# A change to a kernel

A Trainium2 kernel in raw Bass. Each change is traced through the code before it is run; then its result is given, and at the end why.

## The inputs

The reference program's inputs, by name, type and shape:

~~~text
L0_attn_hidden_states: float32 [8, 256, 256]
L0_attn_in_proj_w: float32 [4640, 256]
L0_attn_z_bias: float32 [256]
L0_attn_conv_w: float32 [4352, 4]
L0_attn_conv_b: float32 [4352]
L0_attn_D: float32 [32]
L0_attn_out_proj_w: float32 [256, 256]
L0_attn_norm1_w: float32 [256]
L0_attn_norm2_w: float32 [256]
L0_attn_gate_w: float32 [1024, 256]
L0_attn_up_w: float32 [1024, 256]
L0_attn_down_w: float32 [256, 1024]
L0_ffn_W: float32 [256, 256]
L0_ffn_gate_w: float32 [8, 256]
L0_ffn_A: float32 [8, 16, 256]
L0_ffn_B: float32 [8, 256, 16]
L1_attn_Wq: float32 [256, 256]
L1_attn_bq: float32 [256]
L1_attn_Wk: float32 [256, 256]
L1_attn_bk: float32 [256]
L1_attn_Wv: float32 [256, 256]
L1_attn_bv: float32 [256]
L1_attn_Wo: float32 [256, 256]
L1_attn_bo: float32 [256]
L1_ffn_router_w: float32 [64, 256]
L1_ffn_router_bias: float32 [64]
L1_ffn_gate_w: float32 [64, 64, 256]
L1_ffn_up_w: float32 [64, 64, 256]
L1_ffn_down_w: float32 [64, 256, 64]
L1_ffn_sh_gate_w: float32 [2, 256, 256]
L1_ffn_sh_up_w: float32 [2, 256, 256]
L1_ffn_sh_down_w: float32 [2, 256, 256]
~~~

## The kernel

This version passes the check below. Parts that the changes do not touch are left out, as marked.

~~~python
from contextlib import ExitStack
import concourse.bass as bass
from concourse import mybir
ALU = mybir.AluOpType
ACT = mybir.ActivationFunctionType
AX = mybir.AxisListType
F32 = mybir.dt.float32
BF16 = mybir.dt.bfloat16
U32 = mybir.dt.uint32
P = 128
D = 256
DC = D // P
SEQ = 256
TOKENS = 8 * SEQ
GROUP = 512
ROUNDS = TOKENS // GROUP
TILES = GROUP // P
SEQS = GROUP // SEQ
EPS = 1e-5
HEADS = 32
STATE = 64
HEADDIM = D // HEADS
TAPS = 4
# ... lines 24 to 28 left out
FF = 1024
# ... lines 30 to 34 left out
LAG = 5
E1, TOPK, F1, CAP = 64, 4, 64, 32
# ... lines 37 to 42 stand in the diff
    def __init__(self, banks, full, drained):
        self.banks, self.full_sems, self.drained_sems = banks, full, drained
        self.place, self.count, self.bank_of = {}, [0] * len(banks), {}
        self.base = [0] * len(banks)
    def use(self, key, bank, r=0):
        if (key, r) in self.place:
            raise ValueError(f"{key} has its bank already")
        self.place[key, r] = (bank, self.count[bank])
        self.bank_of[key] = bank
        self.count[bank] += 1
# ... lines 53 to 56 left out
    def before(self, key, r):
        b, n = self.place[key, r]
        return self.drained_sems[b], self.base[b] + n + 1
    def full(self, key, r):
        b, n = self.place[key, r]
        return self.full_sems[b], self.base[b] + n + 1
    def drained(self, key, r):
        b, n = self.place[key, r]
        return self.drained_sems[b], self.base[b] + n + 2
    def fills(self, key, r=None):
        return self.full_sems[self.bank_of[key] if r is None else self.place[key, r][0]]
    def drains(self, key, r=None):
        return self.drained_sems[self.bank_of[key] if r is None else self.place[key, r][0]]
class Signal:
    def __init__(self, sem, per):
        self.sem, self.per = sem, per
    def at(self, r, n):
        return r * self.per + n
def sandwich(nc, A, out):
    with ExitStack() as ctx:
        def sb(name, shape, dt=F32):
            return ctx.enter_context(nc.sbuf_tensor(name, shape, dt))
        def sem(name):
            return ctx.enter_context(nc.semaphore(name))
        consts_cast = sem("consts_cast")
        settled = sem("settled")
        def settle(eng):
            eng.sem_inc(settled, 1)
        def signal(name, per):
            return Signal(sem(name), per)
        banks = [ctx.enter_context(nc.psum_tensor(f"bank{i}", [P, 512], F32)) for i in (0, 1)]
        both_cb = [ctx.enter_context(nc.psum_tensor(f"bank{i}_{i + 1}", [P, 2, 512], F32)) for i in (2, 4, 6)]
# ... lines 89 to 95 stand in the diff
        sh_dram = nc.dram_tensor("sh_dram", (TOKENS, D), F32, kind="Internal").ap()
        ident = sb("ident", [P, P])
        ident_bf = sb("ident_bf", [P, P], BF16)
        qkey_mask = sb("qkey_mask", [P, 2 * P], BF16)
        earlier = sb("earlier", [P, P], BF16)
# ... lines 101 to 104 left out
        half = sb("half", [P, TILES])
# ... lines 106 to 116 left out
        w_lb = sb("w_lb", [P, D])
# ... lines 118 to 123 left out
        xin = sb("xin", [P, TILES, D])
        hn = sb("hn", [P, TILES, D])
# ... lines 126 to 128 left out
        h1 = sb("h1", [P, TILES, D])
        cstage = h1[:, :, :].rearrange("p (a t) d -> p a (t d)", a=2)
        x1 = sb("x1", [P, TILES, D])
        tmp = sb("tmp", [P, TILES, D])
        xf = sb("xf", [P, TILES, D])
        stats = sb("stats", [P, TILES, 6])
        mv = sb("mv", [P, TILES, 2])
        ve = sb("ve", [P, TILES])
        rs = sb("rs", [P, TILES])
# ... lines 138 to 143 left out
        sm1 = sb("sm1", [P, TILES])
        sm = sb("sm", [P, TILES])
        hf = sb("hf", [P, FF // P, GROUP])
# ... lines 147 to 169 left out
        ix = sb("ix", [P, TILES, 8], U32)
        ixf0 = sb("ixf0", [P, TILES, 2])
        ixf = sb("ixf", [P, TILES, TOPK])
# ... lines 173 to 185 stand in the diff
        oh0 = sb("oh0", [P, TILES, 2, EXPERTS0])
        wk = sb("wk", [P, TILES, TOPK])
# ... lines 188 to 208 left out
        before = sb("before", [P, TILES + 1, E1], BF16)
# ... lines 210 to 212 left out
        wts = sb("wts", [P, ROUNDS, TILES * TOPK])
# ... lines 214 to 228 left out
        plan = BankPlan(banks, full, drained)
# ... lines 230 to 315 left out
        CREDIT = 16
# ... lines 317 to 357 left out
        top_ready = signal("top_ready", 1)
        top_exp = signal("top_exp", 1)
# ... lines 360 to 366 stand in the diff
        x3_out = sem("x3_out")
        sh_out = sem("sh_out")
        zero_filled = sem("zero_filled")
# ... lines 370 to 372 left out
        EPAIRS = EGROUPS // 2
# ... lines 374 to 376 left out
        ew = pieces(w_in[:, :, :], EG * D) + pieces(x_pad[:, :, :], EG * D) + pieces(w_gu[:, :, :], EG * D) \
# ... lines 378 to 382 left out
        xg = [(xin, hn, xf, x1)[g // 4][:, g % 4, :] for g in range(EGROUPS)]
        xgT = [uT[:, i, :].rearrange("p (g k s) -> p g k s", g=2, k=DC) for i in range(2)]
        small = w_lora[:, :, :].rearrange("p k n -> p (k n)")
        esg = [small[:, i * P:(i + 1) * P].rearrange("p (g f) -> p g f", g=2) for i in range(2)]
        eh = [small[:, (2 + i) * P:(3 + i) * P] for i in range(2)]
# ... lines 388 to 400 stand in the diff
            tail.use(("XG", p), p % 2)
            tail.use(("GU", p), 2 + p % 2)
            tail.use(("HT", p), 4 + p % 2)
            for g in (2 * p, 2 * p + 1):
# ... lines 405 to 436 stand in the diff
            sp.wait_ge(x3_out, 16 * ROUNDS + CREDIT)
            sp.wait_ge(sh_out, 16 * ROUNDS + CREDIT)
# ... lines 439 to 449 stand in the diff
                    pe.wait_ge(xg_in[g], 16)
                pe.wait_ge(*tail.before(("XG", p), 0))
# ... lines 452 to 456 left out
                mm.then_inc(tail.fills(("XG", p)), 1)
            def gate_up(p):
                pe.wait_ge(*tail.drained(("XG", p), 0))
                pe.wait_ge(*tail.before(("GU", p), 0))
                pe.wait_ge(e_in[p], 64)
                for i in range(2):
                    for e in range(EG):
                        rows = slice(CAP * e, CAP * (e + 1))
# ... lines 465 to 467 left out
                mm.then_inc(tail.fills(("GU", p)), 1)
            def turn_hidden(p):
                pe.wait_ge(*tail.drained(("GU", p), 0))
                pe.wait_ge(*tail.before(("HT", p), 0))
                pe.transpose(tail[("HT", p)][:, 0:P], eh[p % 2], ident[:, :]).then_inc(tail.fills(("HT", p)), 1)
            def down(p):
                pe.wait_ge(*tail.drained(("HT", p), 0))
                for g in (2 * p, 2 * p + 1):
                    pe.wait_ge(*tail.before(("YO", g), 0))
                for e in range(EG):
                    rows = slice(CAP * e, CAP * (e + 1))
                    for i in range(2):
# ... lines 480 to 482 left out
                        if e == EG - 1:
                            mm.then_inc(tail.fills(("YO", 2 * p + i)), 1)
            turn(0)
            gate_up(0)
            for p in range(EPAIRS):
                if p + 1 < EPAIRS:
                    turn(p + 1)
                turn_hidden(p)
# ... lines 491 to 507 stand in the diff
                act.activation(xgT[p % 2].rearrange("p g k s -> p (g k s)"), tail[("XG", p)][:, :], ACT.Copy)\
                    .then_inc(tail.drains(("XG", p)), 1)
# ... lines 510 to 513 left out
            def turned_hidden(p):
                act.wait_ge(*tail.full(("HT", p), 0))
                act.activation(ehT[p % 2], tail[("HT", p)][:, 0:P], ACT.Copy).then_inc(tail.drains(("HT", p)), 1)
            turned_tokens(0)
            gate(0)
            for p in range(EPAIRS):
                if p + 1 < EPAIRS:
                    turned_tokens(p + 1)
# ... lines 522 to 547 stand in the diff
                    pool.wait_ge(x3_out, 16 * ROUNDS + CREDIT)
                pool.indirect_dma_start(
                    out=xg[g], out_offset=None, in_=xn_dram,
                    in_offset=bass.IndirectOffsetOnAxis(ap=tidx[:, g:g + 1], axis=0)).then_inc(xg_in[g], 16)
            def scatter(g):
                pool.wait_ge(*tail.drained(("YO", g), 0))
                pool.indirect_dma_start(
# ... lines 555 to 561 stand in the diff
                gather(g)
# ... lines 563 to 573 stand in the diff
                def step(ins):
# ... lines 575 to 585 stand in the diff
                dve.tensor_tensor(eh[p % 2].rearrange("p (g f) -> p g f", g=2), esg[p % 2],
                                  tail[("GU", p)][:, 0:2 * P].rearrange("p (g j) -> p g j", g=2)[:, :, F1:P],
                                  ALU.mult).then_inc(tail.drains(("GU", p)), 1)
            def results(p):
                if p >= 4:
                    dve.wait_ge(y_out[p % 4], 32 * (p // 4))
                for i in range(2):
# ... lines 593 to 635 stand in the diff
        def tok(r, n=GROUP, o=0):
            return slice(r * GROUP + o, r * GROUP + o + n)
        @block.sync
# ... lines 639 to 645 stand in the diff
                              (cstage[:, 1, 0:2 * P], "qkey_mask"),
                              (cstage[:, 0, TRI:512], "earlier"),
                              (row_parts[:, :, :], "row_parts"),
# ... lines 649 to 655 left out
            def load_weights(g):
# ... lines 657 to 663 left out
                if g == 7:
                    sp.dma_start(w_lora[:, :, :], A["w_lora"]).then_inc(w_sem["lora"], 16)
                    sp.dma_start(w_lb[:, :], A["w_lb"]).then_inc(w_sem["lora"], 16)
                if g == 9:
                    sp.dma_start(w_att[:, :, :, :], A["w_att"]).then_inc(w_sem["att"], 16)
                if g == 11:
                    sp.dma_start(att_rows[:, :, :], A["att_rows"].broadcast_to([P, 2, D])).then_inc(w_sem["att"], 16)
# ... lines 671 to 678 left out
            def broadcast_rows(r):
# ... lines 680 to 686 left out
                if r > 1:
                    sp.wait_ge(sh_out, 16 * (r - 1) + CREDIT)
                    settle(sp)
                for g in range(2 * PAIRS):
                    p, b = steps[g]
                    h = head_of(p, 0)
                    if g == 3 and r > 0:
                        store_rows(r - 1)
                        sp.wait_ge(x3_out, 16 * r + CREDIT)
# ... lines 696 to 699 left out
                    sp.dma_start(crow[g % CROWS], cum_dram[h:h + 5:4, b, :].unsqueeze(0)
                                 .broadcast_to([P, 2, TRI])).then_inc(crow_in[g % CROWS], 16)
                    if r == 0:
                        load_weights(g)
                        if g == 15:
                            sp.wait_ge(pads_zero, PADS)
# ... lines 706 to 717 stand in the diff
                             x1[:, :, :]).then_inc(x3_out, 16)
            def store_shared(r):
                for j in range(2):
                    sp.wait_ge(*plan.drained(("SD", j), r))
                    settle(sp)
# ... lines 723 to 729 stand in the diff
                sp.dma_start(xf[:, :, :], A["x"][tok(r + 1), :]
                             .rearrange("(t p) d -> p t d", p=P)).then_inc(x_ahead, 16)
            def next_x(r):
                sp.wait_ge(x_free.sem, x_free.at(r, 2))
                settle(sp)
# ... lines 735 to 802 left out
        def _(pe):
# ... lines 804 to 822 left out
            def shared_hidden(g, j, d):
                for name, o in (("SG", 2 * g * P), ("SU", SHF + 2 * g * P)):
# ... lines 825 to 832 left out
                    mm.then_inc(plan.fills(key, d), 1)
            def shared_down(j, d, tiles=(0, 1)):
                key = ("SD", j)
                if tiles[0] == 0:
                    for g in range(SHF // P // 2):
                        pe.wait_ge(*plan.drained(("SU", (g, j)), d))
                    pe.wait_ge(*plan.before(key, d))
# ... lines 840 to 844 left out
                if tiles[-1] == 1:
                    mm.then_inc(plan.fills(key, d), 1)
            def positions(d):
                pe.wait_ge(chosen_ready.sem, chosen_ready.at(d, 1))
                pe.wait_ge(*plan.before("pos", d))
                for t in range(TILES):
                    pe.matmul(plan["pos"][:, t * E1:(t + 1) * E1], earlier[:, :], chosen[:, t, :],
                              start=True, stop=False)
                    mm = pe.matmul(plan["pos"][:, t * E1:(t + 1) * E1], ones_bf[:, :], before[:, t, :],
                                   start=False, stop=True)
# ... lines 855 to 864 stand in the diff
            x_cols = [slice(D + c * P, D + (c + 1) * P) for c in range(DC)]
            dt_cols = slice(2 * D, 2 * D + HEADS)
            first_linears(pe, "mix", [("dt", w_in, dt_cols), (("X", 0), w_in, x_cols[0])], 0, -1)
            linear(pe, ("X", 1), w_in, x_cols[1], 0)
            pe.wait_ge(consts_cast, 1)
            for r in range(ROUNDS):
# ... lines 871 to 877 left out
                pe.wait_ge(*plan.before("cumT", r))
# ... lines 879 to 882 left out
                mm.then_inc(plan.fills("cumT"), 1)
# ... lines 884 to 897 left out
                def products(n):
                    p, b, e = uses[n]
                    rows = slice(e * STATE, (e + 1) * STATE)
# ... lines 901 to 906 left out
                def add_y(p, b):
                    pe.wait_ge(*plan.drained(("CB", p, b), r))
                    ns = [2 * step_of[i, b] + e for i in (p - 1, p) for e in range(2)]
                    for i in range(2):
                        for n in ns:
# ... lines 912 to 919 left out
                            else:
                                pe.matmul(y[:, o + P:o + SEQ], x_block(2 * b + 1, q, hq),
                                          s[:, SEQ:TRI], start=False, stop=True,
                                          skip_group_check=True).then_inc(y_added.sem, 1)
# ... lines 924 to 963 left out
                def project_out(c, j):
                    for i in range(2):
                        t = 2 * j + i
                        mm = pe.matmul(plan[("O", j)][:, i * D:(i + 1) * D], yg[:, c, t * P:(t + 1) * P],
                                       w_out[:, c, :], start=c == 0 and i == 0, stop=c == DC - 1,
                                       skip_group_check=True)
# ... lines 970 to 1055 left out
                def scores(n, k):
# ... lines 1057 to 1066 left out
                    if k is not None:
                        bt, ct, et, heads_t = of_pair(k)
                        ot = bt * SEQ
# ... lines 1070 to 1072 left out
                    for half_of_keys in range(2):
                        if n is not None:
                            for i, (h, rows) in enumerate(heads):
                                qh, kh = qT[e][rows, c, o:o + SEQ], kT[e][rows, c, o:o + SEQ]
                                if half_of_keys == 0:
                                    pe.matmul(S[:, i, 0:P], qh[:, 0:P], kh[:, 0:P], start=False, stop=False,
                                              skip_group_check=True)
# ... lines 1080 to 1101 left out
                def add_o(four, parts=(0, 1)):
# ... lines 1103 to 1106 left out
                    for i in parts:
                        for k in (2 * four, 2 * four + 1):
                            b, c, e, heads = of_pair(k)
                            for x, (h, rows) in enumerate(heads):
# ... lines 1111 to 1116 left out
                                else:
                                    mm = pe.matmul(o[:, P:SEQ], v, probs[:, P:SEQ], start=False, stop=True,
                                                   skip_group_check=True)
# ... lines 1120 to 1178 left out
        def _(act):
# ... lines 1180 to 1222 left out
            for r in range(ROUNDS):
                def first_tap(key, dst, j):
                    act.wait_ge(*plan.full(key, r))
                    act.activation(dst, plan[key][:, :], ACT.Identity, bias=conv_b[:, j:j + 1],
                                   scale=conv_w[:, j, TAPS - 1:TAPS]).then_inc(tap0.sem, 1)
# ... lines 1228 to 1260 left out
                def decay(g):
                    p, b = steps[g]
                    for e in range(2):
# ... lines 1264 to 1268 left out
                        act.activation(dec[:, n % 4, 0:SEQ], crow[g % CROWS][:, e, 0:SEQ], ACT.Exp,
                                       bias=cum_tok[:, 2 * b, h:h + 1], scale=-1.0)
                        act.activation(dec[:, n % 4, SEQ:TRI], crow[g % CROWS][:, e, SEQ:TRI], ACT.Exp,
                                       bias=cum_tok[:, 2 * b + 1, h:h + 1], scale=-1.0).then_inc(decayed.sem, 1)
# ... lines 1273 to 1314 left out
                def keep_queries_or_keys(name, c, j):
                    key, cols = (name, c, j), slice(j * HALF, (j + 1) * HALF)
                    act.wait_ge(*plan.full(key, r))
                    for e in range(2):
                        if name == "Q":
                            ins = act.activation(qT[e][:, c, cols], plan.of(key, r)[:, cols], ACT.Identity,
                                                 bias=qbias[:, c, e:e + 1], scale=parity[:, 6 + e:7 + e])
                        else:
                            ins = act.activation(kT[e][:, c, cols], plan.of(key, r)[:, cols], ACT.Identity,
                                                 bias=kbias[:, c, e:e + 1], scale=parity[:, 4 + e:5 + e])
# ... lines 1325 to 1362 left out
        def _(pool):
            def power(n, cols, r):
                pool.wait_ge(var_ready.sem, var_ready.at(r, n))
                pool.tensor_tensor(rs[:, cols], ve[:, cols], half[:, cols], ALU.pow).then_inc(rstd_ready.sem, 1)
            def ahead_power(r, n):
                pool.wait_ge(ahead_var.sem, ahead_var.at(r, n))
                pool.tensor_tensor(rs1[:, :], ve1[:, :], half[:, :], ALU.pow).then_inc(ahead_rstd.sem, 1)
            pool.memset(half[:, :], -0.5).then_inc(pads_zero, 1)
            pool.memset(x_pad[:, :, :], 0.0).then_inc(pads_zero, 1)
            pool.memset(before[:, :, :], 0.0).then_inc(pads_zero, 1)
            pool.memset(table[:, :, :], 0.0).then_inc(pads_zero, 1)
# ... lines 1374 to 1378 left out
            pool.memset(xf[:, :, :], 0.0).then_inc(pads_zero, 1)
            pool.memset(nmax[:, :, :, :], 0.0).then_inc(pads_zero, 1)
            pool.wait_ge(pads_zero, PADS)
# ... lines 1382 to 1394 stand in the diff
            for r in range(ROUNDS):
                for g in range(2 * PAIRS):
                    pool.wait_ge(crow_in[g % CROWS], (r * (2 * PAIRS // CROWS) + g // CROWS) * 16 + 16)
                    settle(pool)
# ... lines 1399 to 1404 left out
                    if g % 2 == 1 and 2 <= p < PAIRS - 1:
# ... lines 1406 to 1409 left out
                        pool.tensor_tensor(x, x, last_product, ALU.add).then_inc(conv_sum.sem, 1)
# ... lines 1411 to 1434 left out
        def _(dve):
# ... lines 1436 to 1488 left out
            count = [0]
            def link(ins):
                count[0] += 1
                ins.then_inc(chain, 1)
                dve.wait_ge(chain, count[0])
# ... lines 1494 to 1582 left out
            def routed_slots(d):
                dve.wait_ge(*plan.full("pos", d))
                dve.tensor_tensor(
                    prod, oh, plan["pos"][:, 0:TILES * E1].rearrange("p (t e) -> p t e", t=TILES)
                    .unsqueeze(2).broadcast_to([P, TILES, TOPK, E1]), ALU.mult).then_inc(plan.drains("pos"), 1)
# ... lines 1588 to 1597 left out
            def routed_top(d):
                link(dve.tensor_reduce(wsum_moe[:, :], lk[:, :, :], AX.X, ALU.max))
                dve.tensor_tensor(lk[:, :, :], lk[:, :, :],
                                  wsum_moe[:, :].unsqueeze(2).broadcast_to([P, TILES, TOPK]),
                                  ALU.subtract).then_inc(top_ready.sem, 1)
            def routed_places(d):
                dve.tensor_tensor(oh_place[:, :, :], place[:, :, :].rearrange("p t k -> p (t k)").unsqueeze(2)
                                  .broadcast_to([P, TILES * TOPK, P]),
                                  iota[:, :].unsqueeze(1).broadcast_to([P, TILES * TOPK, P]),
                                  ALU.is_equal).then_inc(places_ready.sem, 1)
# ... lines 1608 to 1614 stand in the diff
                dve.wait_ge(top_exp.sem, top_exp.at(d, 1))
                link(dve.tensor_reduce(wsum_moe[:, :], wk_moe[:, :, :], AX.X, ALU.add))
                link(dve.reciprocal(wsum_moe[:, :], wsum_moe[:, :]))
                dve.tensor_tensor(wts[:, d, :].rearrange("p (t k) -> p t k", t=TILES),
                                  wk_moe[:, :, :], wsum_moe[:, :].unsqueeze(2).broadcast_to([P, TILES, TOPK]), ALU.mult)
# ... lines 1620 to 1622 left out
            for r in range(ROUNDS):
                norms = [0]
                def ask(variance, cols):
                    norms[0] += 1
                    dve.tensor_scalar(ve[:, cols], variance, EPS, None, ALU.add).then_inc(var_ready.sem, 1)
# ... lines 1628 to 1670 left out
                def tiles(x, cols):
# ... lines 1672 to 1839 left out
                def keep_values(j):
# ... lines 1841 to 1845 left out
                    ins.then_inc(plan.drains(("V", j)), 1)
                def attended(j):
                    dve.wait_ge(*plan.full(("W", j), r))
                    dve.tensor_tensor(h1[:, H[j], :],
                                      plan[("W", j)][:, :].rearrange("p (t d) -> p t d", t=2),
                                      att_rows[:, 1, :].unsqueeze(1).broadcast_to([P, 2, D]),
                                      ALU.add).then_inc(plan.drains(("W", j)), 1)
# ... lines 1853 to 1859 left out
                def routed_moments(j):
                    add_shift(j)
                    moments(tiles(x1, H[j]), H[j])
                    ask(mv[:, H[j], 1], H[j])
                def routed_norm(j):
# ... lines 1865 to 1871 stand in the diff
                    dve.wait_ge(*plan.full(("S", n), r))
                    S = pair_banks(("S", n))
                    col = heads[0][1].start + 16 * (1 - e)
                    for i, cols in enumerate((slice(0, P), slice(P, TRI))):
                        ins = dve.tensor_reduce(nmax[:, n // 4 % 2, i, col:col + 33:32], S[:, :, cols], AX.X,
                                                ALU.max, negate=True)
                    ins.then_inc(plan.drains(("S", n)), 1)
                def keep_maxima(q):
# ... lines 1880 to 1885 left out
                    ins.then_inc(plan.drains(("NM", q)), 1)
                def outputs(f):
# ... lines 1888 to 1891 left out
                    if f == 0 and r > 0:
                        dve.wait_ge(sh_out, 16 * r + CREDIT)
                    flat = tmp[:, e, :]
                    dve.transpose(flat, plan[key][:, 0:SEQ]).then_inc(plan.drains(key), 1)
# ... lines 1896 to 1951 left out
def _layouts(np, i):
# ... lines 1953 to 1961 left out
    low = np.where(q >= k, 0.0, -1e30).astype(f)
    att = [i["L1_attn_" + n] for n in ("Wq", "Wk", "Wv", "Wo")]
    heads = [4 * (4 * (p // 8) + 2 * (p % 2) + e) + p % 8 // 2 for p in range(16) for e in range(2)]
    state = (np.array(heads)[:, None] * 64 + np.arange(64)).ravel()
# ... lines 1966 to 1973 stand in the diff
        "ident": np.eye(128, dtype=f),
        "iota": np.tile(np.arange(128, dtype=f), (128, 1)),
        "parity": np.stack([side * w for w, side in
                            [(1.0, s) for s in (np.arange(128) % 32 < 16, np.arange(128) % 32 >= 16)]
                            + [(1.0, np.arange(128) % 32 == n) for n in (16, 0)]
# ... lines 1979 to 1985 stand in the diff
        "conv_w": np.ascontiguousarray(i["L0_attn_conv_w"][conv_rows].reshape(34, 128, 4).transpose(1, 0, 2)),
        "conv_b": np.ascontiguousarray(i["L0_attn_conv_b"][conv_rows].reshape(34, 128).T),
# ... lines 1988 to 2018 left out
~~~

## The check

Each version is built for the chip and then run in the instruction-level simulator with its race detector on. The run must end, and the outputs must be finite and agree with the reference within bounds. A version can fail by a data race, a semaphore race, a deadlock, NaN or inf, wrong values, a read of memory that it has not written, or a refusal by the build. The simulator fills memory that was never written with NaN and refuses most reads of bytes that still belong to an earlier tile.

## Change 1, to the kernel above

~~~diff
--- before.py
+++ after.py
@@ -37,6 +37,7 @@
 SHF = 512
 SLOTS = E1 * CAP
 NOWHERE = 4 * TOKENS * TOPK
+LANES = P // TOPK
 EG = P // CAP
 EGROUPS = E1 // EG
 class BankPlan:
@@ -89,7 +90,7 @@
         banks += [pair[:, i, :] for pair in both_cb for i in range(2)]
         full = [sem(f"bank_full{i}") for i in range(8)]
         drained = [sem(f"bank_drained{i}") for i in range(8)]
-        xn_dram = nc.dram_tensor("xn_dram", (1 + TOKENS, D), F32, kind="Internal").ap()
+        xn_dram = nc.dram_tensor("xn_dram", (P + TOKENS, D), F32, kind="Internal").ap()
         y_dram = nc.dram_tensor("y_dram", (TOKENS * TOPK, D), F32, kind="Internal").ap()
         cum_dram = nc.dram_tensor("cum_dram", (HEADS, SEQS, TRI), F32, kind="Internal").ap()
         x3_dram = nc.dram_tensor("x3_dram", (TOKENS, D), F32, kind="Internal").ap()
@@ -173,13 +174,12 @@
         group_u = sb("group_u", [P, TILES, TOPK], U32)
         group_f = sb("group_f", [P, TILES, TOPK])
         place = sb("place", [P, TILES, TOPK])
-        row_parts = sb("row_parts", [P, 2, TILES * TOPK])
+        row_parts = sb("row_parts", [P, 3, TILES * TOPK])
         in_group = sb("in_group", [P, TILES * TOPK, EGROUPS])
-        oh_rows = sb("oh_rows", [P, TILES * TOPK, 2, EGROUPS], BF16)
+        oh_rows = sb("oh_rows", [P, TILES * TOPK, 3, EGROUPS], BF16)
         oh_place = yg[:, :, :].rearrange("p c n -> p (c n)").bitcast(BF16).rearrange("p (i q) -> p i q", q=P)
-        table = sb("table", [P, 2, EGROUPS])
+        table = sb("table", [P, 3, EGROUPS])
         row_f = sb("row_f", [P, EGROUPS])
-        row_u = sb("row_u", [P, EGROUPS], U32)
         empty = sb("empty", [P, EGROUPS])
         tidx = sb("tidx", [P, EGROUPS], U32)
         yidx = sb("yidx", [P, EGROUPS], U32)
@@ -360,7 +360,7 @@
         chosen_ready = signal("chosen_ready", 1)
         groups_ready = signal("groups_ready", 1)
         places_ready = signal("places_ready", 1)
-        rows_ready = signal("rows_ready", 2)
+        rows_ready = signal("rows_ready", 3)
         row_chain = signal("row_chain", 1)
         table_chain = sem("table_chain")
         xn_out = sem("xn_out")
@@ -388,13 +388,17 @@
         ehT = [small[:, (4 + i) * P:(5 + i) * P] for i in range(2)]
         yt = [u[:, 2 * i:2 * i + 2, :] for i in range(2)] \
             + [uT_moe[:, i, :].rearrange("p (g d) -> p g d", g=2) for i in range(2)]
-        yk = [hf[:, 2 * s:2 * s + 2, :].rearrange("p a b -> p (a b)").rearrange("p (k d) -> p k d", k=TOPK)
-              for s in range(TILES)]
+        yk = [ew[i].rearrange("p (b d) -> p b d", b=TOPK) for i in range(TOKENS // P)]
+        assert len(yk) <= 3 * (EPAIRS - 2)
         shx = [piece.rearrange("p (a d) -> p a d", a=2)
                for home in (dec[:, :, :], turned_p[:, :, :], xc[:, :, :], sz[:, :, :], yg[:, :, :], w_sgu[:, :, :])
                for piece in pieces(home, 2 * D)]
-        acc = [xin[:, s, :] for s in range(4)]
-        ot = [tmp[:, s, :] for s in range(4)]
+        ot = [tmp[:, s, :] for s in range(4)] + [xin[:, s, :] for s in range(4)]
+        bases = [hn[:, s, :] for s in range(4)]
+        lane_mask, lane_block = w_lb[:, 0:LANES], w_lb[:, LANES:LANES + TOPK]
+        spread = hf[:, 0:4, :].rearrange("p f n -> p (f n)").rearrange("p (t k j) -> p t k j", k=TOPK, j=LANES)
+        stat = [home.rearrange("p a b -> p (a b)").rearrange("p (t b j) -> p t b j", b=TOPK, j=LANES)
+                for home in (h1[:, :, :], hf[:, 6:8, :])]
         tail = BankPlan(banks, full, drained)
         tail.base = plan.count
         for p in range(EPAIRS):
@@ -405,32 +409,38 @@
                 tail.use(("YO", g), 6 + g % 2)
         sums = BankPlan(banks, full, drained)
         sums.base = [n + m for n, m in zip(tail.base, tail.count)]
-        for i in range(TOKENS // P):
-            sums.use(("SUM", i), i % 4)
+        sums.use("lanes", 4)
+        sum_sets = [(2 * q, 2 * q + 1) for q in range(TOKENS // P // 2 - 1)] + [(i,) for i in (TOKENS // P - 2, TOKENS // P - 1)]
+        for q in range(len(sum_sets) - 2):
+            sums.use(("SUM", q), (0, 1, 2, 3, 6, 7, 5)[q])
+        sum_of = {i: sums["lanes" if i >= TOKENS // P - 2 else ("SUM", i // 2)][:, i % 2 * D:(i % 2 + 1) * D] for i in range(TOKENS // P)}
         e_in = [sem(f"e_in{p}") for p in range(EPAIRS)]
         xg_in = [sem(f"xg_in{g}") for g in range(EGROUPS)]
         e_silu = signal("e_silu", EPAIRS)
         y_out = [sem(f"y_out{s}") for s in range(4)]
         tidx_ready = sem("tidx_ready")
         yidx_ready = sem("yidx_ready")
-        yk_in = [sem(f"yk_in{s}") for s in range(TILES)]
+        yk_in = [sem(f"yk_in{i}") for i in range(TOKENS // P)]
         shx_in = [sem(f"shx_in{q}") for q in range(TOKENS // P // 4)]
-        var2 = signal("var2", TOKENS // P)
-        rstd2 = signal("rstd2", TOKENS // P)
-        out_ready = signal("out_ready", TOKENS // P)
-        stored = [sem(f"stored{s}") for s in range(4)]
-        chain2 = signal("dve_chain2", 3 * TOKENS // P)
-        diag = [h1[:, 2 * i:2 * i + 2, :].rearrange("p t (k q) -> p (t k) q", q=P) for i in range(2)]
-        diag_ready = sem("diag_ready")
+        sum_done = sem("sum_done")
+        spread_ready = sem("spread_ready")
+        stat_ready = sem("stat_ready")
+        var2 = sem("var2")
+        rstd2 = sem("rstd2")
+        shift2 = sem("shift2")
+        based = sem("based")
+        out_ready = sem("out_ready")
+        stored = [sem(f"stored{s}") for s in range(len(ot))]
+        chain2 = sem("dve_chain2")
         def load_experts(sp, p):
             for g in (2 * p, 2 * p + 1):
                 sp.dma_start(egu[g], A["w_egu"][:, :, g * EG:(g + 1) * EG, :]).then_inc(e_in[p], 16)
                 rows = slice(g % 2 * F1, g % 2 * F1 + F1)
                 sp.dma_start(edn[p][rows, :, :], A["w_edn"][:, g * EG:(g + 1) * EG, :]).then_inc(e_in[p], 16)
-        def load_results(eng, s, i):
-            eng.dma_start(yk[s].rearrange("p k d -> p (k d)"),
-                          y_dram[i * P * TOPK:(i + 1) * P * TOPK, :].rearrange("(p k) d -> p (k d)", k=TOPK))\
-                              .then_inc(yk_in[s], 16)
+        def load_results(eng, i):
+            eng.dma_start(yk[i].rearrange("p b d -> p (b d)"),
+                          y_dram[i * P * TOPK:(i + 1) * P * TOPK, :].rearrange("(p b) d -> p (b d)", b=TOPK))\
+                              .then_inc(yk_in[i], 16)
         def tail_sync(sp):
             sp.wait_ge(tidx_ready, 1)
             sp.wait_ge(top_ready.sem, top_ready.at(LAST, 1))
@@ -439,11 +449,16 @@
             for i in range(TOKENS // P):
                 for n, sums_dram in enumerate((sh_dram, x3_dram)):
                     sp.dma_start(shx[i][:, n, :], sums_dram[i * P:(i + 1) * P, :]).then_inc(shx_in[i // 4], 16)
+            for s in range(4):
+                sp.wait_ge(y_out[s], 16 * EGROUPS // 4)
+            for i in range(1, TOKENS // P, 2):
+                load_results(sp, i)
             for i in range(TOKENS // P):
-                sp.wait_ge(out_ready.sem, i + 1)
-                sp.dma_start(out[i * P:(i + 1) * P, :], ot[i % 4]).then_inc(stored[i % 4], 16)
-            for s in range(4):
-                sp.wait_ge(stored[s], 16 * (TOKENS // P // 4) + CREDIT)
+                s = i % len(ot)
+                sp.wait_ge(out_ready, i + 1)
+                sp.dma_start(out[i * P:(i + 1) * P, :], ot[s]).then_inc(stored[s], 16)
+            for s in range(len(ot)):
+                sp.wait_ge(stored[s], 16 * (TOKENS // P // len(ot)))
         def tail_tensor(pe):
             def turn(p):
                 for g in (2 * p, 2 * p + 1):
@@ -491,17 +506,28 @@
                 if p + 1 < EPAIRS:
                     gate_up(p + 1)
                 down(p)
-            for i in range(TOKENS // P):
-                s = i % TILES
-                pe.wait_ge(*sums.before(("SUM", i), 0))
-                settle(pe)
-                pe.wait_ge(yk_in[s], 16 * (i // TILES + 1))
-                settle(pe)
-                pe.wait_ge(diag_ready, i + 1)
-                for k in range(TOPK):
-                    mm = pe.matmul(sums[("SUM", i)][:, 0:D], diag[i % 2][:, k, :], yk[s][:, k, :],
-                                   start=k == 0, stop=k == TOPK - 1)
-                mm.then_inc(sums.fills(("SUM", i)), 1)
+            pe.wait_ge(spread_ready, 1)
+            pe.wait_ge(*sums.before("lanes", 0))
+            for t in range(TOKENS // P):
+                mm = pe.matmul(sums["lanes"][:, t * TOPK:(t + 1) * TOPK],
+                               spread[:, t, :, :].rearrange("p k j -> p (k j)"), lane_block, start=True, stop=True)
+            mm.then_inc(sums.fills("lanes"), 1)
+            for q, tiles in enumerate(sum_sets):
+                if q < len(sum_sets) - 2:
+                    pe.wait_ge(*sums.before(("SUM", q), 0))
+                for i in tiles:
+                    acc = sum_of[i]
+                    if i % 4 == 0:
+                        pe.wait_ge(shx_in[i // 4], 128)
+                    pe.matmul(acc, ident[:, :], shx[i][:, 0, :], start=i % 2 == 0, stop=False, skip_group_check=True)
+                    pe.wait_ge(yk_in[i], 16)
+                    if i % (TOKENS // P // 2) == 0:
+                        pe.wait_ge(stat_ready, 1 + i // (TOKENS // P // 2))
+                    for b in range(TOPK):
+                        rows = slice(LANES * b, LANES * (b + 1))
+                        mm = pe.matmul(acc[rows, :], stat[i // 8][:, i % 8, b, :], yk[i][:, b, :],
+                                       start=False, stop=i % 2 == 1, skip_group_check=True)
+                mm.then_inc(sum_done, 1)
         def tail_scalar(act):
             def turned_tokens(p):
                 act.wait_ge(*tail.full(("XG", p), 0))
@@ -522,26 +548,17 @@
                 turned_hidden(p)
                 if p + 1 < EPAIRS:
                     gate(p + 1)
-            def diagonals(i):
-                if i >= 2:
-                    act.wait_ge(*sums.full(("SUM", i - 2), 0))
-                for k in range(TOPK):
-                    w = wts[:, i // TILES, i % TILES * TOPK + k:i % TILES * TOPK + k + 1]
-                    ins = act.activation(diag[i % 2][:, k, :], ident[:, :], ACT.Copy, scale=w)
-                ins.then_inc(diag_ready, 1)
-            diagonals(0)
-            diagonals(1)
             for s in range(4):
                 act.wait_ge(y_out[s], 16 * EGROUPS // 4)
-            for s in range(TILES):
-                load_results(act, s, s)
-            for i in range(TOKENS // P):
-                if i + 2 < TOKENS // P:
-                    diagonals(i + 2)
-                else:
-                    act.wait_ge(*sums.full(("SUM", i), 0))
-                if i + TILES < TOKENS // P:
-                    load_results(act, i % TILES, i + TILES)
+            for i in range(0, TOKENS // P, 2):
+                load_results(act, i)
+            for q, tiles in enumerate(sum_sets):
+                act.wait_ge(shift2, q + 1)
+                for i in tiles:
+                    if i >= len(bases):
+                        act.wait_ge(out_ready, i - len(bases) + 1)
+                    act.activation(bases[i % len(bases)], shx[i][:, 1, :], ACT.Identity,
+                                   bias=sm[:, i % TILES:i % TILES + 1]).then_inc(based, 1)
         def tail_pool(pool):
             def gather(g):
                 if g == 12:
@@ -555,7 +572,7 @@
                     out=y_dram, out_offset=bass.IndirectOffsetOnAxis(ap=yidx[:, g:g + 1], axis=0),
                     in_=yt[g // 2 % 4][:, g % 2, :], in_offset=None, bounds_check=TOKENS * TOPK - 1,
                     oob_is_err=False).then_inc(y_out[g // 2 % 4], 16)
-            pool.wait_ge(xn_out, 16 * ROUNDS + CREDIT)
+            pool.wait_ge(xn_out, 16 * TOPK * ROUNDS + CREDIT)
             pool.wait_ge(zero_filled, ZERO_FILL)
             pool.wait_ge(tidx_ready, 1)
             for g in range(EGROUPS):
@@ -563,11 +580,14 @@
             pool.wait_ge(yidx_ready, 1)
             for g in range(EGROUPS):
                 scatter(g)
-            for i in range(TOKENS // P):
-                s = i % TILES
-                pool.wait_ge(var2.sem, i + 1)
-                pool.tensor_tensor(rs[:, s:s + 1], ve[:, s:s + 1], half[:, 0:1], ALU.pow)\
-                    .then_inc(rstd2.sem, 1)
+            for q, tiles in enumerate(sum_sets):
+                cols = slice(tiles[0] % TILES, tiles[-1] % TILES + 1)
+                pool.wait_ge(var2, q + 1)
+                pool.tensor_tensor(rs[:, cols], ve[:, cols], half[:, cols], ALU.pow).then_inc(rstd2, 1)
+                pool.wait_ge(rstd2, q + 1)
+                if tiles[0] >= TILES:
+                    pool.wait_ge(based, tiles[-1] - TILES + 1)
+                pool.tensor_tensor(sm[:, cols], sm1[:, cols], rs[:, cols], ALU.mult).then_inc(shift2, 1)
         def tail_vector(dve, shared_gate, routed_chosen_logits, routed_top, routed_weights):
             def result_rows():
                 steps = [0]
@@ -575,11 +595,13 @@
                     steps[0] += 1
                     ins.then_inc(table_chain, 1)
                     dve.wait_ge(table_chain, steps[0])
-                step(dve.scalar_tensor_tensor(row_f[:, :], table[:, 0, :], 64.0, table[:, 1, :], ALU.mult, ALU.add))
-                step(dve.tensor_copy(row_u[:, :], row_f[:, :]))
-                dve.tensor_scalar(tidx[:, :], row_u[:, :], 2, None, ALU.logical_shift_right).then_inc(tidx_ready, 1)
-                step(dve.tensor_scalar(empty[:, :], row_f[:, :], 0.0, float(NOWHERE), ALU.is_equal, ALU.mult))
-                dve.scalar_tensor_tensor(yidx[:, :], row_f[:, :], -float(TOPK), empty[:, :], ALU.add, ALU.add)\
+                dve.scalar_tensor_tensor(tidx[:, :], table[:, 0, :], float(P), table[:, 1, :], ALU.mult, ALU.add)\
+                    .then_inc(tidx_ready, 1)
+                step(dve.scalar_tensor_tensor(row_f[:, :], table[:, 0, :], float(P * TOPK), table[:, 1, :],
+                                              ALU.mult, ALU.add))
+                step(dve.tensor_scalar(empty[:, :], table[:, 0, :], 0.0, float(NOWHERE), ALU.is_equal, ALU.mult))
+                step(dve.scalar_tensor_tensor(row_f[:, :], table[:, 2, :], float(P), row_f[:, :], ALU.mult, ALU.add))
+                dve.scalar_tensor_tensor(yidx[:, :], row_f[:, :], -float(P * TOPK), empty[:, :], ALU.add, ALU.add)\
                     .then_inc(yidx_ready, 1)
             def gate(p):
                 dve.wait_ge(e_silu.sem, e_silu.at(0, p + 1))
@@ -593,43 +615,60 @@
                     key = ("YO", 2 * p + i)
                     dve.wait_ge(*tail.full(key, 0))
                     dve.tensor_copy(yt[p % 4][:, i, :], tail[key][:, 0:D]).then_inc(tail.drains(key), 1)
+            count = [0]
+            def link2(ins):
+                count[0] += 1
+                ins.then_inc(chain2, 1)
+                dve.wait_ge(chain2, count[0])
             result_rows()
             for g in range(2):
                 shared_gate(g, 1, g, LAST)
             routed_chosen_logits(LAST)
             routed_top(LAST)
             routed_weights(LAST)
+            link2(dve.tensor_reduce(lane_mask, ident[:, :].rearrange("p (a j) -> p j a", j=LANES), AX.X, ALU.add))
+            link2(dve.tensor_reduce(lane_block, ident[:, :].rearrange("p (b j) -> p b j", j=LANES), AX.X, ALU.add))
             gate(0)
             for p in range(EPAIRS):
                 if p + 1 < EPAIRS:
                     gate(p + 1)
                 results(p)
-            count = [0]
-            def link(ins):
-                count[0] += 1
-                ins.then_inc(chain2.sem, 1)
-                dve.wait_ge(chain2.sem, count[0])
-            def finish(i):
-                s = i % TILES
-                dve.wait_ge(rstd2.sem, i + 1)
-                dve.wait_ge(stored[i % 4], CREDIT + 16 * (i // 4))
-                a = acc[s]
-                link(dve.tensor_scalar(a, a, mv[:, s, 0:1], rs[:, s:s + 1], ALU.subtract, ALU.mult))
-                dve.tensor_tensor(ot[i % 4], shx[i][:, 1, :], a, ALU.add).then_inc(out_ready.sem, 1)
-            for i in range(TOKENS // P):
-                s = i % TILES
-                dve.wait_ge(shx_in[i // 4], 128)
-                dve.wait_ge(*sums.full(("SUM", i), 0))
-                dve.tensor_tensor(acc[s], sums[("SUM", i)][:, 0:D], shx[i][:, 0, :], ALU.add)\
-                    .then_inc(sums.drains(("SUM", i)), 1)
-                dve.wait_ge(*sums.drained(("SUM", i), 0))
-                link(dve.bn_stats(stats[:, s, :], acc[s]))
-                settle(dve)
-                link(dve.bn_aggr(mv[:, s, :], stats[:, s, :]))
-                dve.tensor_scalar(ve[:, s:s + 1], mv[:, s, 1:2], EPS, None, ALU.add).then_inc(var2.sem, 1)
-                if i >= 1:
-                    finish(i - 1)
-            finish(TOKENS // P - 1)
+                if p == 3:
+                    dve.tensor_tensor(spread, wts[:, :, :].rearrange("p r (t k) -> p (r t) k", k=TOPK).unsqueeze(3)
+                                      .broadcast_to([P, TOKENS // P, TOPK, LANES]),
+                                      lane_mask.unsqueeze(1).unsqueeze(1)
+                                      .broadcast_to([P, TOKENS // P, TOPK, LANES]), ALU.mult).then_inc(spread_ready, 1)
+            dve.wait_ge(*sums.full("lanes", 0))
+            for h in range(2):
+                n = TOKENS // P // 2
+                dve.tensor_tensor(stat[h], sums["lanes"][:, h * n * TOPK:(h + 1) * n * TOPK]
+                                  .rearrange("p (t b) -> p t b", b=TOPK).unsqueeze(3).broadcast_to([P, n, TOPK, LANES]),
+                                  lane_mask.unsqueeze(1).unsqueeze(1).broadcast_to([P, n, TOPK, LANES]),
+                                  ALU.mult).then_inc(stat_ready, 1)
+            def finish(q):
+                tiles = sum_sets[q]
+                dve.wait_ge(rstd2, q + 1)
+                for i in tiles:
+                    s = i % len(ot)
+                    if i >= len(ot):
+                        dve.wait_ge(stored[s], 16 * (i // len(ot)))
+                    dve.wait_ge(based, i + 1)
+                    dve.scalar_tensor_tensor(ot[s], sum_of[i], rs[:, i % TILES:i % TILES + 1],
+                                             bases[i % len(bases)], ALU.mult, ALU.add).then_inc(out_ready, 1)
+            for q, tiles in enumerate(sum_sets):
+                cols = slice(tiles[0] % TILES, tiles[-1] % TILES + 1)
+                dve.wait_ge(sum_done, q + 1)
+                for i in tiles:
+                    ins = dve.bn_stats(stats[:, i % TILES, :], sum_of[i])
+                link2(ins)
+                for i in tiles:
+                    ins = dve.bn_aggr(mv[:, i % TILES, :], stats[:, i % TILES, :])
+                link2(ins)
+                dve.tensor_scalar(sm1[:, cols], mv[:, cols, 0], -1.0, None, ALU.mult)
+                dve.tensor_scalar(ve[:, cols], mv[:, cols, 1], EPS, None, ALU.add).then_inc(var2, 1)
+                if q >= 1:
+                    finish(q - 1)
+            finish(len(sum_sets) - 1)
         def head_of(p, e):
             return 4 * (4 * (p // 8) + 2 * (p % 2) + e) + p % 8 // 2
         block = ctx.enter_context(nc.Block())
@@ -639,7 +678,7 @@
         def _(sp):
             for b in drained:
                 sp.sem_inc(b, 1)
-            for free in (x3_out, sh_out, xn_out, *stored):
+            for free in (x3_out, sh_out, xn_out):
                 sp.sem_inc(free, CREDIT)
             sp.dma_start(xin[:, :, :], A["x"][0:GROUP, :].rearrange("(t p) d -> p t d", p=P)).then_inc(x_in, 16)
             for dst, name in ((ident[:, :], "ident"), (iota[:, :], "iota"), (parity[:, :], "parity"),
@@ -706,12 +745,13 @@
                         if g >= 15 and g - 15 < TOKENS * TOPK // GROUP:
                             fill_results(g - 15)
                 if r == 0:
-                    sp.dma_start(xn_dram[0:1, :], xf[0:1, 0, :]).then_inc(zero_filled, 16)
+                    sp.dma_start(xn_dram[0:P, :], xf[:, 0, :]).then_inc(zero_filled, 16)
             def store_rows(r):
                 sp.wait_ge(u_ready.sem, u_ready.at(r, 8))
                 settle(sp)
-                sp.dma_start(xn_dram[tok(r, GROUP, 1), :].rearrange("(t p) d -> p t d", p=P),
-                             xf[:, :, :]).then_inc(xn_out, 16)
+                lanes = xn_dram[tok(r, GROUP, P), :].rearrange("(t j b) d -> b j t d", j=LANES, b=TOPK)
+                for b in range(TOPK):
+                    sp.dma_start(lanes[b], xf[LANES * b:LANES * (b + 1), :, :]).then_inc(xn_out, 16)
                 sp.wait_ge(x3_ready.sem, x3_ready.at(r, 2))
                 settle(sp)
                 sp.dma_start(x3_dram[tok(r), :].rearrange("(t p) d -> p t d", p=P),
@@ -723,7 +763,7 @@
                 sp.dma_start(sh_dram[tok(r), :].rearrange("(t p) d -> p t d", p=P),
                              tmp[:, :, :]).then_inc(sh_out, 16)
             def ahead_x(r):
-                sp.wait_ge(xn_out, 16 * r + CREDIT)
+                sp.wait_ge(xn_out, 16 * TOPK * r + CREDIT)
                 settle(sp)
                 sp.wait_ge(zero_filled, ZERO_FILL)
                 settle(sp)
@@ -855,10 +895,10 @@
                 mm.then_inc(plan.fills("pos"), 1)
             def add_to_table(d):
                 pe.wait_ge(*plan.before("table", d))
-                pe.wait_ge(rows_ready.sem, rows_ready.at(d, 2))
+                pe.wait_ge(rows_ready.sem, rows_ready.at(d, 3))
                 pe.wait_ge(places_ready.sem, places_ready.at(d, 1))
                 for i in range(TILES * TOPK):
-                    mm = pe.matmul(plan["table"][:, 0:2 * EGROUPS], oh_place[:, i, :],
+                    mm = pe.matmul(plan["table"][:, 0:3 * EGROUPS], oh_place[:, i, :],
                                    oh_rows[:, i, :, :].rearrange("p h g -> p (h g)"), start=i == 0,
                                    stop=i == TILES * TOPK - 1)
                 mm.then_inc(plan.fills("table"), 1)
@@ -1382,13 +1422,13 @@
             def spread_rows(d):
                 pool.wait_ge(groups_ready.sem, groups_ready.at(d, 1))
                 settle(pool)
-                for h in range(2):
+                for h in range(3):
                     pool.tensor_tensor(oh_rows[:, :, h, :], in_group[:, :, :], row_parts[:, h, :].unsqueeze(2)
                                        .broadcast_to([P, TILES * TOPK, EGROUPS]), ALU.mult)\
                                            .then_inc(rows_ready.sem, 1)
-                pool.wait_ge(rows_ready.sem, rows_ready.at(d, 2))
+                pool.wait_ge(rows_ready.sem, rows_ready.at(d, 3))
                 settle(pool)
-                pool.tensor_scalar(row_parts[:, 0, :], row_parts[:, 0, :], float(GROUP * TOPK // 64), None, ALU.add)\
+                pool.tensor_scalar(row_parts[:, 0, :], row_parts[:, 0, :], float(TILES), None, ALU.add)\
                     .then_inc(row_chain.sem, 1)
                 pool.wait_ge(row_chain.sem, row_chain.at(d, 1))
                 settle(pool)
@@ -1608,7 +1648,7 @@
             def add_rows(d):
                 dve.wait_ge(*plan.full("table", d))
                 dve.tensor_tensor(table[:, :, :], table[:, :, :],
-                                  plan["table"][:, 0:2 * EGROUPS].rearrange("p (h g) -> p h g", h=2),
+                                  plan["table"][:, 0:3 * EGROUPS].rearrange("p (h g) -> p h g", h=3),
                                   ALU.add).then_inc(plan.drains("table"), 1)
                 dve.wait_ge(*plan.drained("table", d))
             def routed_weights(d):
@@ -1865,7 +1905,7 @@
                     answered()
                     if j == 0:
                         dve.wait_ge(zero_filled, ZERO_FILL)
-                        dve.wait_ge(xn_out, r * 16 + CREDIT)
+                        dve.wait_ge(xn_out, r * 16 * TOPK + CREDIT)
                     normed(tiles(x1, H[j]), xf, H[j]).then_inc(u_ready.sem, 1)
                 def maxima(n):
                     b, c, e, heads = of_pair(n)
@@ -1966,8 +2006,11 @@
     conv_rows = np.concatenate([np.arange(256), 256 + state, 2304 + state])
     pairs = 512 + state.reshape(16, 1, 128) + 2048 * np.arange(2)[None, :, None]
     proj_rows = np.concatenate([np.arange(512), np.arange(4608, 4640), pairs.ravel()])
-    rows = (4 * (128 * np.arange(4)[None, :, None] + np.arange(128)[:, None, None])
-            + np.arange(4)[None, None, :] + 4).reshape(128, 16)
+    lane = np.arange(128)
+    rows = np.zeros((128, 3, 4, 4), f)
+    rows[:, 0] = 1 + np.arange(4)[:, None]
+    rows[:, 1] = (4 * (lane % 32) + lane // 32)[:, None, None]
+    rows[:, 2] = np.arange(4)
     gu = np.concatenate([i["L1_ffn_gate_w"], i["L1_ffn_up_w"]], 1)
     a = {
         "x": np.ascontiguousarray(i["L0_attn_hidden_states"].reshape(-1, 256)),
@@ -1979,7 +2022,7 @@
                             + [(1.0, np.arange(128) % 32 != n) for n in (16, 0)]
                             + [(0.25, s) for s in (np.arange(128) % 32 < 16, np.arange(128) % 32 >= 16)]], 1).astype(f),
         "qkey_mask": np.concatenate([low.T, low.T], 1),
-        "row_parts": np.stack([rows // 64, rows % 64], 1).astype(f),
+        "row_parts": rows.reshape(128, 3, 16),
         "earlier": (k < q).astype(f),
         "chan": channels(i["L0_attn_z_bias"], np.repeat(i["L0_attn_D"], 8), i["L0_attn_norm1_w"],
                          i["L0_attn_norm2_w"], i["L1_attn_bq"], i["L1_attn_bk"]),
~~~

### Trace

1. Hunks in order.
- `LANES = 32`. `xn_dram` gets P leading rows instead of 1.
- `row_parts`, `oh_rows` and `table` go from 2 parts to 3; `row_u` goes.
- `rows_ready` counts 3 per round.
- `yk` moves from `hf` to `ew[0..15]`; `ot` has eight slots (`tmp`, `xin`); `bases` is `hn`; `lane_mask` and `lane_block` lie in `w_lb`; `spread` and `stat` lie in `hf` and `h1`.
- `sums` gets "lanes" in bank 4 and seven pair banks; `sum_sets` and `sum_of` are new.
- New semaphores: `sum_done`, `spread_ready`, `stat_ready`, `shift2`, `based`, 16 `yk_in`, 8 `stored`.
- The sync, tensor, scalar, pool and vector tails are rewritten.
- `store_rows` issues four DMAs, so `xn_out` moves 64 per round. The table matmul is 48 columns wide, and the host layout of `row_parts` changes.

2. Row numbers. For lane p = 32b+j of tile T, `rows` gives part 0 = 1+T (plus `float(TILES)` = 4 per round), part 1 = 4j+b, part 2 = k. `tidx` = 128(1+T)+4j+b. `store_rows` writes lane 32b+j of tile t through "(t j b) d -> b j t d" at P+512r+128t+4j+b, the same row. Round 0, tile 0, lane 33: 128+5 both ways. Round 3, tile 3, lane 127: 2048+127 both ways. An empty place has 0 and reads row 0, written from the zeroed `xf`. The bf16 parts are at most 16, 127 and 3, all exact.

3. `yidx` = 512(1+T)+4j+b+128k-512 = 512T+128k+4j+b. An empty place gives 32768-512 = 32256, above the bound 8191, and is skipped. The last real one is 512*15+384+127 = 8191. The load "(p b) d" puts that row at partition 32k+j, block b. Does the matmul want it there? "lanes" computes the sum over p of `wts[p,t,k]*lane_mask[p,j]*lane_block[p,b]`, which is w(32b+j, k) at partition 32k+j, column 4t+b. `stat` spreads it diagonally over j, so `acc[32b:32b+32]` receives the four choices of each lane. The values agree.

4. `xn_out`. The waits are `16 * TOPK * r + CREDIT` on sync, `r * 16 * TOPK + CREDIT` on vector and `16 * TOPK * ROUNDS + CREDIT` on pool: 16, 80, 144, and 272 at the end. Each asks for every DMA so far, so no partial mixture of increments satisfies one.

5. Table. Three pool products give `rows_ready` 3 per round, and both waits use `at(d, 3)`. The matmul's 3*16 = 48 columns match `add_rows`. In `result_rows`, `row_f` and `empty` are each passed through `step` before their readers. This closes.

6. `yk` over expert weights. Could a load overwrite weights in use? Both load queues first wait for `y_out[s]` = 64 on all four. The scatters wait for `drained(("YO", g))`, which follows `down`, so every weight read is finished. Whether `hf` serves another tail buffer at `p == 3`, when `spread` is written, depends on left-out lines; nothing is concluded.

7. `w_lb`, `h1`, `hn`, `xin`, `tmp`. `lane_mask` is written after the vector engine has waited for LAST's table, and `link2` waits for it before use. `wts` of LAST is written before the `link2` instructions on the same queue, whose completions are awaited. `shx` loads follow the `sh_out` wait on sync, and PE's `shx_in` wait feeds `sum_done`, `var2`, `shift2` and `based`, which orders the reads of `shx` and the overwrite of `tmp`. `shx_in` reaches 4*2*16 = 128.

8. Small statistics. q=0 uses columns 0:2, q=1 uses 2:4, q=2 uses 0:2 again. Vector overwrites `mv`, `sm1` and `ve` at q=2 after `finish(0)`, which waited for `based` 1 and 2, and so for `shift2` 1. Pool overwrites `sm` only after `based >= 5-4+1 = 2`. For q=8 (tile 15, column 3) it needs `based >= 12`, the count of tile 11, the previous user. `bases` for tile 4 waits `out_ready >= 1`. Tile 8 of `ot` waits `stored[0] >= 16`, and the final wait is 32 for two stores. No cycle appears: `finish(q-1)` needs only `rstd2` and `based` of q-1.

9. Operands. `scalar_tensor_tensor` in `finish` has one PSUM tensor (`sum_of[i]`) and one SBUF tensor; the stat products likewise. Each small matmul writes 32 partitions starting at 0, 32, 64 or 96. Each bank is 512 columns, two tiles of 256.

10. Accumulation bits. For even i, the identity matmul with `start` clears the bank on all four quadrants, then sets columns 0:256. For odd i, `start` is False and columns 256:512 have clear bits, so the first write overwrites. The PSUM page of the Trainium skill states that rule. For the pair sets (0,1) to (12,13), `sum_done` is raised after both tiles, so vector reads only once PE has left that bank. Banks 0,1,2,3,6,7,5 are distinct and each is entered through `before`.

11. The last two sets are `(14,)` and `(15,)`. `sum_of` gives both the bank of "lanes": `sums["lanes" if i >= TOKENS // P - 2 ...]`, bank 4, columns 0:256 for 14 and 256:512 for 15. Is the old content read first? `stat[0]` and `stat[1]` read "lanes"; PE waits `stat_ready >= 2` at i=8, before tile 14. This closes.

12. Is bank 4 quiet while tile 14 is read? After tile 14 the last matmul raises `sum_done` to 8. Vector then passes `dve.wait_ge(sum_done, 8)` and issues `dve.bn_stats(stats[:, 2, :], sum_of[14])`, a read of bank 4 on all 128 partitions. PE goes on to q=8. `if q < len(sum_sets) - 2` is 8 < 7, false, so there is no `before` wait. 15%4 is 3, so no `shx_in` wait. It issues `pe.matmul(acc, ident[:, :], shx[15][:, 0, :], ...)` into bank 4, columns 256:512, all quadrants. The next wait, `yk_in[15]`, is a load and orders nothing against vector. Sixteen more matmul-sized writes could not be needed to overlap: the first alone starts as soon as tile 14 is done.

13. Correction to step 12's count: tile 15 has one identity matmul and four small ones. All five lack an edge to the read of tile 14. `finish(7)` reads `sum_of[14]` again, but only at iteration q=8, after `sum_done` 9, so that read is ordered. The unordered pair is `bn_stats` of tile 14 against the matmuls of tile 15.

14. Does the disjointness of columns excuse it? The Trainium skill's PSUM page says a TensorE write and a VectorE read in one bank and quadrant collide even at disjoint columns, and that guarding must be by bank. Every pair set keeps this discipline; the split set does not.

15. Weighing. Row mapping, weights, counters and buffer reuse close. The unordered access in bank 4 exists on every run, since no wait connects the two, though the physical overlap depends on `yk_in[15]` and vector's lag. The remaining doubt is whether the detector works by bank or by bytes. The forecast is a PSUM bank conflict between PE on tile 15 and vector's statistics on tile 14.

Verdict before the run: it fails with a data race (chance of passing: 36 in 100).

### Result

The version failed with a data race.

~~~text
PsumBankConflict: PSUM bank conflict (core 0): DVE READ(bank4_5) and the earlier PE WRITE(bank4_5) both use PSUM bank 4, partitions 0-31, and nothing orders them: the earlier instruction is PE instruction #3624 and engine DVE is only synchronized with PE instructions through #3623.
Prior Instruction I-5858 :  PE Matmult out=[dt.float32@bank4_5_set+256:[[1024, 128], [1, 256]]] in=[dt.float32@w_sgu_set+1024:[[2048, 128], [1, 256]], dt.float32@ident_set:[[128, 128], [1, 128]]] start_tensor_calc=False stop_tensor_calc=False tile_size=(128, 128) tile_position=(0, 0) 
Current Instruction I-13321 : DVE BNStats wait:S[sum_done]>=8 out=[dt.float32@stats_set+12:[[24, 128], [1, 6]]] in=[dt.float32@bank4_5_set:[[1024, 128], [1, 256]]]  update:S[dve_chain2]++1
~~~

## Trying a fix

Steps 12 and 13 found it: the current DVE BNStats with `sum_done` >= 8 reads tile 14, and PE instruction #3624, tile 15's identity matmul at `bank4_5_set+256`, has no edge to it. PE needs a wait on `var2` >= 8; `out_ready` 15 would deadlock, since `finish(7)` follows `sum_done` 9.

~~~diff
--- before.py
+++ after.py
@@ -516,4 +516,6 @@
                 if q < len(sum_sets) - 2:
                     pe.wait_ge(*sums.before(("SUM", q), 0))
+                if q == len(sum_sets) - 1:
+                    pe.wait_ge(var2, q)
                 for i in tiles:
                     acc = sum_of[i]
~~~

The eighth `var2` follows the awaited statistics of tile 14, so tile 15 enters bank 4 after that read; `finish(7)` reads it only after `sum_done` 9. No cycle arises: `var2` 8 needs only `sum_done` 8 and earlier finishes. The ninth increment is ordered after PE's wait, through `sum_done` 9. The remaining risk is wrong values or a late fault that the stop hid. Chance of passing: 88 in 100.

The patched version passed the check.

The run confirms that the wait on `var2` at 8 closes the bank 4 pair and that no deadlock, later race or wrong value follows in this check; the patched version was not run on a chip. The patch cures the fault. It gives up the overlap of tile 15's matmuls with tile 14's statistics. By the printed `link2` calls, `chain2` at 17 would release PE after `bn_stats` alone, before `bn_aggr`.

## Why change 1 failed

The deciding rule is the one on the Trainium skill's PSUM page that step 14 cites. Before the change each tile's sum had a bank to itself, `i % 4`, and PE entered it through `sums.before(("SUM", i), 0)`, so a refill waited for the drain. A chip can meet the fault too: where the accesses overlap, the page reports `PSUM_COLLISION` and mostly wrong data for the reader (not run here).

The trace in hindsight. The trace's forecast was right, and steps 12 and 13 decided it.

Step 15 is false in "the physical overlap depends on `yk_in[15]`": the identity matmul is issued before that wait, as step 12 had said, and it is the write in the message. Step 12's "Sixteen more matmul-sized writes" was put right by step 13: one plus four. Step 4's list leaves out 208, the vector wait `r * 16 * TOPK + CREDIT` at r=3; its reason holds for that value too. Step 8's "needs only" leaves out `stored[s]`, which `finish` awaits from tile 8 on; that store waits only for the `out_ready` of a tile eight earlier, so no cycle follows. Step 14's "must be by bank" is stricter than the page, which guards by bank and quadrant; both accesses here span all four quadrants, so the forecast stands.

The result settles step 15's doubt: for two engines in one bank and quadrant, as PE and vector are here, the checker goes by bank, since columns 0:256 and 256:512 share no bytes. Step 6 left the `hf` user at `p == 3` open because of left-out lines; the patched version ran through it with no race reported.

To carry over. When two accumulation results share a PSUM bank and a 32-partition quadrant but are signalled to the reader one at a time, look for a wait that keeps the second result's first matmul behind every earlier-released read of the first; disjoint columns do not replace it.
